# A change to a kernel

A Trainium2 kernel in raw Bass. Each change is traced through the code before it is run; then its result is given, and at the end why.

## The inputs

From the reference program:

~~~python
kernel_name = 'mk_vit_tower_d2_tok_img768_r4_d709d2'
~~~

The reference program's inputs, by name, type and shape:

~~~text
x: float32 [64, 3, 64, 64]
L0_tok_gamma: float32 [3840]
L0_tok_beta: float32 [3840]
L0_tok_W: float32 [3840, 192]
L0_tok_b: float32 [192]
L0_attn_qkv_w: float32 [576, 192]
L0_attn_qkv_b: float32 [576]
L0_attn_out_w: float32 [192, 192]
L0_attn_out_b: float32 [192]
L0_ffn_router_w: float32 [192, 8]
L0_ffn_router_b: float32 [8]
L0_ffn_w1: float32 [8, 192, 288]
L0_ffn_b1: float32 [8, 288]
L0_ffn_w2: float32 [8, 288, 192]
L0_ffn_b2: float32 [8, 192]
L1_attn_ln1_w: float32 [192]
L1_attn_ln1_b: float32 [192]
L1_attn_ln2_w: float32 [192]
L1_attn_ln2_b: float32 [192]
L1_attn_decay: float32 [192]
L1_attn_first: float32 [192]
L1_attn_Wk_a: float32 [192, 192]
L1_attn_Wv_a: float32 [192, 192]
L1_attn_Wr_a: float32 [192, 192]
L1_attn_Wo_a: float32 [192, 192]
L1_attn_Wk_f: float32 [768, 192]
L1_attn_Wv_f: float32 [192, 768]
L1_attn_Wr_f: float32 [192, 192]
L1_ffn_Wg: float32 [8, 192]
L1_ffn_bg: float32 [8]
L1_ffn_Wqkv: float32 [576, 192]
L1_ffn_bqkv: float32 [576]
L1_ffn_Wproj: float32 [192, 192]
L1_ffn_bproj: float32 [192]
L1_ffn_A: float32 [8, 16, 192]
L1_ffn_ba: float32 [8, 16]
L1_ffn_Bm: float32 [8, 576, 16]
L1_ffn_bb: float32 [8, 576]
~~~

## The kernel

This version passes the check below. Parts that the changes do not touch are left out, as marked.

~~~python
from contextlib import ExitStack
import numpy as np
from concourse import mybir
F32 = mybir.dt.float32
F16 = mybir.dt.float16
ALU = mybir.AluOpType
ACT = mybir.ActivationFunctionType
AX = mybir.AxisListType.X
P = 128
C = 192
CB = C - P
SEQ = 16
NT = 8
TOK = NT * P
HALF = TOK // 2
# ... lines 16 to 19 left out
E = 8
# ... lines 21 to 40 left out
R_OUT, R_RT, R_PJ, R_GT, R_N = 0, C, C + E, 2 * C + E, 2 * C + 2 * E
LATE = {}
# ... lines 43 to 48 left out
EARLY = {"qkv0": 0, "out0": 3 * C, "router": 4 * C}
# ... lines 50 to 63 left out
class Fills:
    def __init__(self):
        self.bank, self.before, self.done, self.release = {}, {}, {}, {}
        self.latest, self.count, self.total = {}, {}, 0
    def add(self, name, bank=None, by=None, at=None, counted=True):
        if bank is None:
            bank = self.total % 8
        self.bank[name] = bank
        self.before[name] = self.latest.get(bank)
        self.latest[bank] = name
        if by == "order":
            self.release[name] = None
            return
        by = by or f"bank_free{bank}"
        self.count[by] = at or self.count.get(by, 0) + 1
        self.release[name] = (by, self.count[by])
        if counted:
            self.total += 1
            self.done[name] = self.total
def plan_fills():
    f = Fills()
    def busy(name):
        f.add(("busy", name), by="order")
    def gated(hf):
        busy(("ce", hf))
        f.add(("ce", hf))
        f.add(("la", hf), by="hw_ready", at=2 * hf + 1)
    def norm(phase, pairs=range(4)):
        for pr in pairs:
            if phase.startswith("mix"):
                f.add(("x", phase, pr), by="xf_ready")
            else:
                f.add(("x", phase, pr), by="x_ready", at=4 * PHASES.index(phase) + pr + 1)
    for t in range(NT + 1):
        if t < NT:
            f.add(("tokT", t, 0))
            f.add(("tokT", t, 1), by="tokx_ready")
# ... lines 101 to 106 left out
    def attention(a):
        for step, hf in ATTENTION_ORDER:
            if a == 0 and (step, hf) == ("st", 0):
                norm("attn0", (3,))
                busy("st")
            if a == 1 and (step, hf) == ("values1", 0):
                gated(1)
            if a == 1 and (step, hf) == ("st", 0):
# ... lines 115 to 118 left out
                norm("moe", (0, 1))
            if (step, hf) in (("pt", 1), ("pj", 1)) or a == 1 and step == "qkv":
                busy((step, a, hf))
            if step == "qkv":
                for s in SLOTS:
                    f.add(("qkv", a, hf, s[0]), by="qkv_ready")
            elif step in ("values0", "values1"):
# ... lines 126 to 134 stand in the diff
            for n, _, _ in unit_chunks(u):
                f.add(("h", n), bank=n % 4, by="gelu_ready")
            if u == 0:
                f.add(("x", "moe", 2), bank=4, by="x_ready", at=7)
                f.add(("x", "moe", 3), bank=5, by="x_ready", at=8)
                f.add(("busy", "router0"), bank=6, by="order")
                f.add("router0", bank=6)
        if u:
            for pr in range(2):
                f.add(("y", u - 1, pr), bank=4 + 2 * ((u - 1) % 2) + pr)
            if u == 2:
                for hf in range(2):
                    f.add(("ct", hf), bank=4 + hf, by="ct_ready")
            if u == UNITS - 1:
                for pr in range(2):
                    f.add(("x", "mix1", pr), bank=pr, by="xf_ready")
# ... lines 151 to 153 left out
    def kvr(*names):
        for name in names:
            f.add(name, by="kvr_ready")
# ... lines 157 to 161 left out
    for b in range(3):
        for i in range(2):
            f.add(("gap", b, i), by="gap_read")
        if b == 0:
            kvr(("k", 2))
        for i in range(3):
            f.add(("over", b, i), by="ew_ready")
# ... lines 169 to 174 left out
    for pr in range(4):
# ... lines 176 to 180 left out
    for m in range(6):
        if m == 3:
            norm("mix2", (2, 3))
        f.add(("kf", 0, m), by="relu_ready")
    for pr in range(2):
        f.add(("r", 0, pr), by="tanh_ready")
    for m in range(6):
        f.add(("kf", 1, m), by="relu_ready")
    for pr in range(2):
        f.add(("kv", 0, pr))
    for pr in range(2):
        f.add(("r", 1, pr), by="tanh_ready")
    for pr in range(2):
# ... lines 194 to 200 left out
ATTENTION_ORDER = (("qkv", 0), ("st", 0), ("values0", 0), ("s", 0), ("values1", 0), ("qkv", 1), ("pt", 0), ("ot", 0),
                   ("st", 1), ("pj", 0), ("values0", 1), ("s", 1), ("values1", 1), ("pt", 1), ("ot", 1), ("pj", 1))
# ... lines 203 to 206 left out
def build(nc, tok_x, tok_w, tok_wh, tok_g, tok_bt, tok_b, early, moe1, moe2, moe_b2, late, full, cols, rows, consts,
          out):
    f = plan_fills()
    with ExitStack() as ctx:
        def sb(name, shape, dt=F32):
            return ctx.enter_context(nc.sbuf_tensor(name, shape, dt))
        def sem(name):
            return ctx.enter_context(nc.semaphore(name))
# ... lines 215 to 243 left out
        T_WORDS = 6144
        T = sb("T", [P, T_WORDS])
        BW = HALF + 1
        RW = 3 * BW
        R = sb("R", [P, 14 * RW])
        Q = sb("Q", [P, 6144])
# ... lines 250 to 255 stand in the diff
        tok_in = [R[:, 8192 + 960 * i:8192 + 960 * (i + 1)] for i in range(3)]
        tx_n = [R[:, 1024 * i:1024 * i + 1024] for i in range(2)]
        tx_f = [R[:, 2048 + 1024 * i:3072 + 1024 * i].rearrange("p (k n) -> p k n", k=8) for i in range(2)]
        wf = R[:, 4096:4096 + 1536].rearrange("p (k n) -> p k n", k=8)
        gbt = R[:, 7168:7168 + 64]
        scaled = R[:, 14080:14080 + 3 * 5 * C].rearrange("p (k s n) -> p k s n", k=3, s=5)
        raw_early = R[:, 12416:12416 + 2 * EARLY_N].rearrange("p (k n) -> p k n", k=2)
        KAbd = R[:, 0:4096].bitcast(F16).rearrange("p (l s n) -> p l s n", l=2, s=SH)
        KVBbd = R[:, 4096:6144].bitcast(F16).rearrange("p (l s n) -> p l s n", l=2, s=SH)
        VAbd = R[:, 6144:10240].bitcast(F16).rearrange("p (l s n) -> p l s n", l=2, s=SH)
        VA = R[:, 12288:16384].bitcast(F16).rearrange("p (l s n) -> p l s n", l=2, s=SH)
        VB = R[:, 10240:11264].bitcast(F16).rearrange("p (l s n) -> p l s n", l=2, s=SH // 2)
        M1 = 2304
        raw_m1a = T[:, 0:M1]
        raw_m1b = T[:, M1:2 * M1]
        raw_m2 = T[:, 0:NCH * C]
        m1a = R[:, 16384:16384 + M1].bitcast(F16).rearrange("p (l n) -> p l n", l=2)
        m1b = R[:, 16384 + M1:16384 + 2 * M1].bitcast(F16).rearrange("p (l n) -> p l n", l=2)
        m2 = sb("m2", [P, 2, NCH * C], F16)
        def qv(at, n):
            return Q[:, at:at + n].bitcast(F16)
# ... lines 277 to 286 stand in the diff
        ge = [Q[:, 512 * i:512 * i + 512] for i in range(3)]
        hgh = [Q[:, 1536 + 512 * i:1792 + 512 * i].bitcast(F16) for i in range(6)]
        hgl = [Q[:, 1792 + 512 * i:2048 + 512 * i].bitcast(F16) for i in range(6)]
        ctT = Q[0:E, 4608:5632]
        sy_ah = Q[:, 0:512].bitcast(F16)
        sy_al = Q[:, 512:1024].bitcast(F16)
        sy_bh = Q[:, 1024:1280].bitcast(F16)
        sy_bl = Q[:, 1280:1536].bitcast(F16)
        sy_hi = (sy_ah[:, 0:HALF], sy_bh, sy_ah[:, HALF:TOK])
        sy_lo = (sy_al[:, 0:HALF], sy_bl, sy_al[:, HALF:TOK])
        kfr = [Q[:, 1536 + 512 * i:2048 + 512 * i] for i in range(2)]
        kfs = [R[:, 512 * i:512 + 512 * i] for i in range(2)]
        kfh = Q[:, 3072:4608].bitcast(F16).rearrange("p (m n) -> p m n", m=6)
        kfl = Q[:, 4608:6144].bitcast(F16).rearrange("p (m n) -> p m n", m=6)
        kfh = (kfh, R[:, 8192:9728].bitcast(F16).rearrange("p (m n) -> p m n", m=6))
        kfl = (kfl, R[:, 9728:11264].bitcast(F16).rearrange("p (m n) -> p m n", m=6))
        tr_ = R[:, 2048:2048 + 4 * 2 * C].rearrange("p (r n) -> p r n", r=4)
        uu = R[:, 6144:6144 + 4 * C].rearrange("p (r n) -> p r n", r=2)
        xt_f = {n: v.rearrange("p (r t k n) -> p r t k n", r=4, t=2, k=2)
                for n, v in (("mix1", R[:, 4 * RW:4 * RW + 2048]), ("mix2", R[:, 4096:6144]))}
        EV = Q[:, 2048:2048 + 3 * HALF]
        crep1 = R[:, 19456:20480].rearrange("p (t n) -> p t n", t=NT)
        ceF = R[:, 16384:17408]
        hwF = R[:, 17408:17920]
        hw_hi = R[:, 17920:18432].bitcast(F16)
        hw_lo = R[:, 18432:18944].bitcast(F16)
        cstack = R[:, 18944:19456].bitcast(F16)
        r_ = [R[:, RW * i:RW * (i + 1)] for i in range(14)]
# ... lines 315 to 328 left out
        act_step = sem("act_step")
# ... lines 330 to 335 left out
        hi_ready = sem("hi_ready")
# ... lines 337 to 343 left out
        qkv_ready = sem("qkv_ready")
        bd_ready = sem("bd_ready")
        st_ready = sem("st_ready")
        v_act_ready = sem("v_act_ready")
        v_dve_ready = sem("v_dve_ready")
        smax_ready = sem("smax_ready")
        gmax_ready = sem("gmax_ready")
# ... lines 351 to 357 stand in the diff
        gelu_ready = sem("gelu_ready")
        hp_ready = sem("hp_ready")
        kvr_ready = sem("kvr_ready")
        mx_ready = sem("mx_ready")
        gap_read = sem("gap_read")
        prod_ready = sem("prod_ready")
        re_ready = sem("re_ready")
# ... lines 365 to 371 left out
        xf_ready = sem("xf_ready")
        relu_ready = sem("relu_ready")
        sq_ready = sem("sq_ready")
        kf_ready = sem("kf_ready")
        tanh_ready = sem("tanh_ready")
        ce_ready = sem("ce_ready")
        hw_ready = sem("hw_ready")
# ... lines 379 to 385 stand in the diff
        moe_pieces = []
        for a in range(0, M1, 576):
            moe_pieces.append((raw_m1a[:, a:a + 576], m1a[:, 0, a:a + 576], m1a[:, 1, a:a + 576], WS))
        for a in range(0, M1, 576):
            moe_pieces.append((raw_m1b[:, a:a + 576], m1b[:, 0, a:a + 576], m1b[:, 1, a:a + 576], WS))
        for a in range(0, NCH * C, 576):
            moe_pieces.append((raw_m2[:, a:a + 576], m2[:, 0, a:a + 576], m2[:, 1, a:a + 576], WS))
# ... lines 393 to 405 left out
        def _(sp):
# ... lines 407 to 426 left out
            sp.wait_ge(act_step, 2)
# ... lines 428 to 441 left out
        def _(pool):
# ... lines 443 to 454 left out
            def low_part(n, raw, hi, lo):
                pool.wait_ge(whi, n + 1)
                nc.gpsimd.tensor_tensor(lo, raw, hi, ALU.subtract).then_inc(wlo, 1)
# ... lines 458 to 533 left out
        def _(act):
            hn = [0]
            def filled(name):
                act.wait_ge(psum_filled, f.done[name])
            def x_high(phase, pairs_=range(4)):
                for pr in pairs_:
                    name = ("x", phase, pr)
                    filled(name)
                    nc.scalar.activation(X_hi[:, 2 * pr:2 * pr + 2],
                                         bank(name).rearrange("p (t k n) -> p t k n", t=2, k=2),
                                         ACT.Copy).then_inc(hi_ready, 1)
                    hn[0] += 1
            def tok_norm(t):
                act.wait_ge(nbias_ready, t + 1)
                x, n, s_, b = tok_in[t % 3], tx_n[t % 2], rstd[:, t:t + 1], nbias[:, t % 2:t % 2 + 1]
                nc.scalar.activation(n[:, 0:FEAT], x, ACT.Identity, scale=s_, bias=b).then_inc(tokn_ready, 1)
# ... lines 550 to 560 left out
            nc.scalar.activation(wf[:, 6], raw_wh[:, 0], ACT.Copy, scale=gbt[:, 30:31]).then_inc(act_step, 1)
            nc.scalar.activation(wf[:, 7], raw_wh[:, 1], ACT.Copy, scale=gbt[:, 31:32]).then_inc(act_step, 1)
            tok_norm(1)
            for t in range(NT):
                for i in range(2):
# ... lines 566 to 569 left out
                    nc.scalar.activation(tx_f[t % 2][:, 4 * i:4 * i + 4, :], bank(name), ACT.Copy).then_inc(
# ... lines 571 to 573 left out
                if t == 0:
                    act.wait_ge(loaded["cols"], 48)
                    nc.scalar.activation(col16[:], col[:], ACT.Copy, scale=WS).then_inc(cols_ready, 1)
                    act.wait_ge(loaded["consts"], 16)
                    nc.scalar.activation(id16[:], K[:, K_ID:K_ID + P], ACT.Copy).then_inc(cols_ready, 1)
                    act.wait_ge(const_ready, 1)
                    for a, b, s_ in ((R_OUT, C, WS * WS), (R_RT, E, WS), (R_PJ, C, WS * WS), (R_GT, E, WS)):
                        nc.scalar.activation(row2[0:1, a:a + b], rowr[:, a:a + b], ACT.Copy,
                                             scale=s_).then_inc(cols_ready, 1)
                if t in (1, 2):
                    act.wait_ge(loaded["early"], 16)
                    w = (early_a, early_b)[t - 1]
                    nc.scalar.activation(w[:, 0, :], raw_early[:, t - 1], ACT.Copy, scale=WS).then_inc(wearly, 1)
                if t in (4, 6):
                    x_high("attn0", (t // 2 - 2,))
            def high_part(raw, hi, lo, scale):
                nc.scalar.activation(hi, raw, ACT.Copy, scale=scale).then_inc(act_step, 1)
                ast[0] += 1
                nc.scalar.activation(raw, raw, ACT.Copy, scale=scale).then_inc(whi, 1)
            ast = [2]
            def x_high_affine(phase, pairs_):
                for pr in pairs_:
                    act.wait_ge(xf_ready, xf[0] + 1)
                    xf[0] += 1
                    nc.scalar.activation(X_hi[:, 2 * pr:2 * pr + 2], xt_f[phase][:, pr], ACT.Copy).then_inc(hi_ready, 1)
                    hn[0] += 1
            xf = [0]
            def attention(a, before, spare=lambda step: None):
                cb = C_QB0 if a == 0 else C_QB1
                def values(hf, hl):
                    for g in (1, 3):
                        name = ("va", a, hf, hl, g)
                        filled(name)
                        nc.scalar.activation(VA[:, hl, 8 * g:8 * g + 8, :],
                                             bank(name).bitcast(F16).rearrange("p (s n) -> p s n", s=8),
                                             ACT.Copy).then_inc(v_act_ready, 1)
                    name = ("vb", a, hf, hl)
                    filled(name)
                    nc.scalar.activation(VB[:, hl], bank(name).bitcast(F16).rearrange("p (s n) -> p s n", s=16),
                                         ACT.Copy).then_inc(v_act_ready, 1)
                for step, hf in ATTENTION_ORDER:
                    if (step, hf) in before:
                        before[step, hf]()
                    if step == "qkv":
# ... lines 618 to 620 left out
                        for i, (s, o, m) in enumerate(SLOTS):
                            name = ("qkv", a, hf, s)
                            filled(name)
                            nc.scalar.activation(pairs[s][0:m, 0, :], bank(name)[0:m], ACT.Identity,
                                                 bias=col16[0:m, cb + i:cb + i + 1]).then_inc(hi_ready, 1)
                            hn[0] += 1
                    elif step in ("values0", "values1"):
                        values(hf, int(step[-1]))
                    elif step == "s":
                        for pr in range(2):
                            act.wait_ge(smax_ready, 2 * (2 * a + hf) + pr + 1)
                            nc.scalar.activation(SM[:, pr], SM[:, pr], ACT.Exp).then_inc(exp_ready, 1)
                    elif step == "pt":
                        for pr in range(2):
                            name = (step, a, hf, pr)
                            filled(name)
                            nc.scalar.activation(PT[:, 0, pr], bank(name)[:, 0:3 * P].rearrange("p (k n) -> p k n", k=3),
                                                 ACT.Copy).then_inc(hi_ready, 1)
# ... lines 639 to 650 stand in the diff
            spare_pieces = {("qkv", 0): 3, ("st", 0): 5, ("ot", 0): 1, ("st", 1): 2, ("pt", 1): 2,
                            ("ot", 1): 1}
            def moe_high(step):
                for _ in range(spare_pieces.get(step, 0)):
                    if mp[0] < NM:
                        if mp[0] in (0, N1):
                            act.wait_ge(loaded["moe"], 16 if mp[0] == 0 else 32)
                        high_part(*moe_pieces[mp[0]])
                        mp[0] += 1
            attention(0, {("st", 0): lambda: x_high("attn0", (3,)), ("pj", 1): lambda: x_high("moe", (0, 1))}, moe_high)
# ... lines 661 to 669 left out
            for u in range(UNITS):
                for n, c, slot in unit_chunks(u):
                    filled(("h", n))
# ... lines 673 to 675 left out
                    nc.scalar.activation(ge[n % 3], bank(("h", n)), ACT.Gelu, bias=b,
                                         scale=1.0 / WS).then_inc(act_step, 1)
                    ast[0] += 1
                    if u >= 2:
                        filled(("y", u - 2, 1))
                    nc.scalar.activation(hgh[slot], bank(("h", n)), ACT.Gelu, bias=b,
                                         scale=1.0 / WS).then_inc(gelu_ready, 1)
# ... lines 683 to 686 left out
                if u == 3:
                    for hf in range(2):
                        name = ("ct", hf)
                        filled(name)
                        nc.scalar.activation(ctT[:, HALF * hf:HALF * (hf + 1)], bank(name)[0:E],
                                             ACT.Copy).then_inc(ct_ready, 1)
# ... lines 693 to 699 left out
            def kvr(*names):
                for name in names:
                    n, block = name
                    dst, fn, sc = {"k": (rK, ACT.Copy, 1 / WS), "v": (rV, ACT.Copy, 1 / WS),
                                   "r": (rT, ACT.Tanh, 0.5 / WS)}[n]
                    filled(name)
                    nc.scalar.activation(start(dst, block), bank(name), fn, scale=sc).then_inc(kvr_ready, 1)
            def decays(b):
                dec = C_DECB if b == 1 else C_DECA
                for i, (e1, e2) in enumerate(((start(E1f, b), start(E2f, b)), (start(E1b, b), start(E2b, b)))):
                    name = ("gap", b, i)
                    filled(name)
                    nc.scalar.activation(e2, bank(name), ACT.Relu, bias=col[:, dec:dec + 1]).then_inc(act_step, 1)
# ... lines 713 to 715 left out
                    act.wait_ge(act_step, ast[0])
# ... lines 717 to 719 left out
            def weights(b):
                fir = C_FIRB if b == 1 else C_FIRA
                for i, e in enumerate((start(Mf, b), start(Mb, b, 1), start(rK, b))):
# ... lines 723 to 725 left out
                    nc.scalar.activation(e, bank(name), ACT.Exp, bias=u).then_inc(ew_ready, 1)
            def sy_high(b):
                act.wait_ge(sy_ready, 2 * b + 1)
                nc.scalar.activation(sy_hi[b], start(E1b, b), ACT.Copy).then_inc(hi_ready, 1)
# ... lines 730 to 744 left out
            def ffn_high(hf):
                for m in range(6):
# ... lines 747 to 752 left out
                    nc.scalar.activation(kfh[hf][:, m], kfr[m % 2], ACT.Square).then_inc(hi_ready, 1)
# ... lines 754 to 764 left out
            def gate_exp(hf):
                act.wait_ge(gmax_ready, 2 + hf)
                ts = slice(4 * hf, 4 * hf + 4)
                nc.scalar.activation(gat[:, 1, ts], gat[:, 1, ts], ACT.Exp).then_inc(exp_ready, 1)
            def gated(hf):
                sl = slice(HALF * hf, HALF * (hf + 1))
                name = ("ce", hf)
                filled(name)
                nc.scalar.activation(ceF[:, sl], bank(name), ACT.Copy).then_inc(ce_ready, 1)
                nc.scalar.activation(cstack[0:E, sl], bank(name)[0:E], ACT.Copy).then_inc(act_step, 1)
                nc.scalar.activation(cstack[64:64 + E, sl], bank(name)[0:E], ACT.Copy).then_inc(hi_ready, 1)
                ast[0] += 1
                act.wait_ge(hw_ready, 2 * hf + 1)
                nc.scalar.activation(hw_hi[:, sl], hwF, ACT.Copy).then_inc(hi_ready, 1)
# ... lines 779 to 785 left out
        def _(dve):
# ... lines 787 to 794 left out
            def filled(name):
                dve.wait_ge(psum_filled, f.done[name])
# ... lines 797 to 800 left out
            def next_high():
                hn[0] += 1
                dve.wait_ge(hi_ready, hn[0])
# ... lines 804 to 883 left out
            def x_low(phase, pairs_=range(4)):
                for pr in pairs_:
# ... lines 886 to 889 left out
                    V.tensor_tensor(X_hi[64:P, 2 * pr:2 * pr + 2, 1], b[64:P, :, 1], X_hi[64:P, 2 * pr:2 * pr + 2, 1],
                                    ALU.subtract).then_inc(x_ready, 1)
            def x_affine(phase, pairs_):
                wa, wb, ba, bb = {"mix1": (C_LN1WA, C_LN1WB, C_LN1BA, C_LN1BB),
                                  "mix2": (C_LN2WA, C_LN2WB, C_LN2BA, C_LN2BB)}[phase]
                for pr in pairs_:
                    name = ("x", phase, pr)
                    filled(name)
                    b = bank(name).rearrange("p (t k n) -> p t k n", t=2, k=2)
                    V.tensor_scalar(xt_f[phase][:, pr, :, 0], b[:, :, 0], col[:, wa:wa + 1], col[:, ba:ba + 1],
                                    ALU.mult, ALU.add).then_inc(dve_step, 1)
                    chain[0] += 1
                    V.tensor_scalar(xt_f[phase][:, pr, :, 1], b[:, :, 1], col[:, wb:wb + 1], col[:, bb:bb + 1],
                                    ALU.mult, ALU.add).then_inc(xf_ready, 1)
            def x_affine_low(phase, pairs_):
                for pr in pairs_:
                    next_high()
                    x = xt_f[phase]
                    V.tensor_tensor(X_lo[:, 2 * pr:2 * pr + 2], x[:, pr, :, 0], X_hi[:, 2 * pr:2 * pr + 2, 0],
                                    ALU.subtract)
                    V.tensor_tensor(X_hi[64:P, 2 * pr:2 * pr + 2, 1], x[64:P, pr, :, 1],
                                    X_hi[64:P, 2 * pr:2 * pr + 2, 1], ALU.subtract).then_inc(x_ready, 1)
            def attention(a, after_pair):
                cb = C_QB0 if a == 0 else C_QB1
                def low(hf, i):
# ... lines 915 to 917 left out
                    V.scalar_tensor_tensor(pairs[s][0:m, 1, :], bank(name)[0:m], col16[0:m, cb + i:cb + i + 1],
                                           pairs[s][0:m, 0, :], ALU.add, ALU.subtract).then_inc(qkv_ready, 1)
# ... lines 920 to 927 left out
                def softmax_in(hf, pr):
                    name = ("s", a, hf, pr)
                    filled(name)
# ... lines 931 to 940 left out
                    V.tensor_tensor(SM[:, pr], SM[:, pr], smx[:, pr, 0][:, :, None].broadcast_to([P, 2 * NH, SEQ]),
                                    ALU.subtract).then_inc(smax_ready, 1)
# ... lines 943 to 948 left out
                                    ALU.mult).then_inc(p_ready, 1)
                def values(hf, hl):
                    for g in (0, 2):
                        name = ("va", a, hf, hl, g)
                        filled(name)
                        V.tensor_copy(VA[:, hl, 8 * g:8 * g + 8, :],
                                      bank(name).bitcast(F16).rearrange("p (s n) -> p s n", s=8)).then_inc(v_dve_ready, 1)
# ... lines 956 to 963 stand in the diff
                        V.tensor_reduce(ST[:, pr, 0:2], bank(name).rearrange("p (t l n) -> p t n l", t=2, l=2), AX,
                                        ALU.add).then_inc(st_ready, 1)
                        name = ("st", a, hf, 2 * pr + 1)
                        filled(name)
                        two_columns(ST[:, pr, 2], bank(name)[:, 0:2 * P]).then_inc(st_ready, 1)
                def probabilities_low(hf):
                    for pr in range(2):
                        name = ("pt", a, hf, pr)
                        next_high()
# ... lines 973 to 989 stand in the diff
                        name = ("pj", a, hf, pr)
                        filled(name)
                        t = 4 * hf + 2 * pr
                        V.scalar_tensor_tensor(H[:, t:t + 2],
                                               bank(name)[:, 0:2 * C].rearrange("p (t n) -> p t n", t=2),
                                               1.0 / (WS * WS), H[:, t:t + 2], ALU.mult,
# ... lines 996 to 1044 left out
            def gate_logits(name, tiles):
                nt = tiles.stop - tiles.start
                filled(name)
# ... lines 1048 to 1053 left out
                V.tensor_tensor(g[:, 1], g[:, 0], gsum[:, 0, tiles][:, :, None].broadcast_to(small),
                                ALU.subtract).then_inc(gmax_ready, 1)
# ... lines 1056 to 1078 left out
            for t in range(NT):
# ... lines 1080 to 1088 left out
                if t == 2:
                    dve.wait_ge(cols_ready, 6)
                    for a, b, s in ((R_OUT, C, WS * WS), (R_RT, E, WS), (R_PJ, C, WS * WS), (R_GT, E, WS)):
                        V.scalar_tensor_tensor(row2[32:33, a:a + b], rowr[:, a:a + b], s, row2[0:1, a:a + b], ALU.mult,
                                               ALU.subtract).then_inc(cols_ready, 1)
                if t in (4, 5):
                    w = (early_a, early_b)[t - 4]
                    dve.wait_ge(wearly, t - 3)
                    V.scalar_tensor_tensor(w[:, 1], raw_early[:, t - 4], WS, w[:, 0], ALU.mult,
                                           ALU.subtract).then_inc(early_low, 1)
# ... lines 1099 to 1115 left out
            for u in range(UNITS + 1):
                if u == UNITS:
                    x_affine_low("mix1", (0, 1))
                if u < UNITS:
                    for n, _, slot in unit_chunks(u):
                        dve.wait_ge(gelu_ready, n + 1)
                        V.tensor_tensor(hgl[slot], ge[n % 3], hgh[slot], ALU.subtract).then_inc(hp_ready, 1)
# ... lines 1123 to 1208 left out
            def outputs(b):
# ... lines 1210 to 1221 left out
                V.tensor_tensor(sy_lo[b], start(E1b, b), sy_hi[b], ALU.subtract).then_inc(sy_ready, 1)
# ... lines 1223 to 1238 left out
            def ffn_low(hf):
                for m in range(6):
# ... lines 1241 to 1247 left out
                    V.tensor_tensor(kfl[hf][:, m], kfs[m % 2], kfh[hf][:, m], ALU.subtract).then_inc(kf_ready, 1)
# ... lines 1249 to 1272 left out
            def gated(hf):
                sl = slice(HALF * hf, HALF * (hf + 1))
                name = ("ce", hf)
                next_high()
                V.tensor_tensor(cstack[32:32 + E, sl], bank(name)[0:E], cstack[0:E, sl],
                                ALU.subtract).then_inc(bank_free[f.bank[name]], 1)
# ... lines 1279 to 1286 left out
                V.tensor_tensor(hw_lo[:, sl], hwF, hw_hi[:, sl], ALU.subtract).then_inc(hw_ready, 1)
# ... lines 1288 to 1292 left out
        def _(pe):
            T_ = nc.tensor
            def free(name):
                if f.before[name] and f.release[f.before[name]]:
                    by, count = f.release[f.before[name]]
                    pe.wait_ge(readers[by], count)
            def busy(name, n):
                free(("busy", name))
                for _ in range(n):
                    mm(bank(("busy", name)), early_a[:, 0, 512:640], early_a[:, 0, 0:512], True, True)
            def mm(o, w, x, start, stop):
                return T_.matmul(o, w, x, start=start, stop=stop, skip_group_check=True)
# ... lines 1305 to 1307 left out
            def beta(chunks):
                b = bank("beta")[:, 0:C]
                for k in chunks:
                    pe.wait_ge(tokw_in[min(k, 6)], 16)
                    for s in range(5 if k < 6 else 1):
                        w = raw_w[:, k, s] if k < 6 else raw_wh[:, k - 6]
                        c = 32 + (5 * k + s if k < 6 else 24 + k)
                        last = mm(b, gbt[:, c:c + 1].broadcast_to([P, P]), w, (k, s) == (3, 0), k == 7)
# ... lines 1316 to 1325 left out
            def tok_product(t):
                name = ("tok", t)
                pe.wait_ge(tokx_ready, t + 1)
                if t == 0:
                    pe.wait_ge(tokw_ready, 1)
                    pe.wait_ge(act_step, 2)
# ... lines 1332 to 1334 left out
                for k in range(8):
                    last = mm(o, tx_f[t % 2][:, k], wf[:, k], k == 0, k == 7)
                last.then_inc(psum_filled, 1)
            xc = [0]
            def turn(phase, pairs_=range(4)):
                for pr in pairs_:
# ... lines 1341 to 1344 left out
                    for j in range(2):
# ... lines 1346 to 1348 left out
                        T_.transpose(o[:, j, 1], x[:, j, CB:C], ident)
                    for j in range(2):
                        last = T_.transpose(o[0:CB, j, 1], x[:, j, P:C], ident)
                    last.then_inc(psum_filled, 1)
            def by_rows(o, wa, wb, col0, m, hf, more=()):
                xa, xb = X_hi[:, 4 * hf:4 * hf + 4, 0], X_hi[:, 4 * hf:4 * hf + 4, 1]
                xl = X_lo[:, 4 * hf:4 * hf + 4]
                s = slice(col0, col0 + m)
                mm(o, wa[:, 0, s], xa, True, False)
                mm(o, wa[:, 0, s], xl, False, False)
                mm(o, wa[:, 1, s], xa, False, False)
                mm(o, wb[:, 0, s], xb, False, False)
# ... lines 1361 to 1368 stand in the diff
                if bias is not None:
                    mm(o, ones[:], row2[:, bias:bias + (s.stop - s.start)], False, False)
                return mm(o, b, wb[:, 1, s], False, True)
            def attention(a, x_pairs, before):
                wa, wb = (early_a, early_b) if a == 0 else (late_a, late_b)
                def qkv(hf):
                    c0 = 0 if a == 0 else LATE["qkv1"]
                    if x_pairs:
                        pe.wait_ge(x_ready, x_pairs + 2 * hf)
                    for i, (s, o, m) in enumerate(SLOTS):
# ... lines 1379 to 1381 left out
                        if a == 1:
                            pe.wait_ge(hw_ready, 2 * hf + 2)
                            sl = slice(HALF * hf, HALF * (hf + 1))
                            bh, bl = fullp[:, 0, FW + o:FW + o + m], fullp[:, 1, FW + o:FW + o + m]
                            bb = fullp[0:72, 0, FW + 576 + o:FW + 576 + o + m]
                            more = ((bh, hw_hi[:, sl]), (bh, hw_lo[:, sl]), (bl, hw_hi[:, sl]), (bb, cstack[0:72, sl]))
                        by_rows(bank(name)[0:m], wa, wb, c0 + o, m, hf, more).then_inc(psum_filled, 1)
                def columns(g, s, images):
                    n = 16 * min(images, 8 - s)
                    return slice(16 * g, 16 * g + n), slice(16 * s, 16 * s + n)
                def scores(hf):
# ... lines 1393 to 1397 left out
                    for pr in range(2):
                        name = ("st", a, hf, 2 * pr)
                        free(name)
                        for t in (2 * pr, 2 * pr + 1):
                            k = t % 2
                            oa = bank(name)[:, 2 * P * k:2 * P * (k + 1)].rearrange("p (l n) -> p l n", l=2)
                            for s in range(8):
# ... lines 1405 to 1407 left out
                                mm(oa[:, :, o], KAbd[:, 0, g], qa[:, :, q], True, False)
                                last = mm(oa[:, 0, ol], KAbd[:, 1, g], qa[:, 0, ql], False, True)
                        last.then_inc(psum_filled, 1)
                        name = ("st", a, hf, 2 * pr + 1)
                        free(name)
                        ob = [bank(name)[CB * k:CB * k + CB, 0:2 * P].rearrange("p (l n) -> p l n", l=2) for k in range(2)]
                        for s in range(8):
                            for k in range(2):
                                g = 16 * pr + 8 * k + s
                                q, o = columns(g, s, near)
                                mm(ob[k][:, :, o], KVBbd[0:CB, 0, g], qb[0:CB, :, q], True, False)
                            for k in range(2):
                                g = 16 * pr + 8 * k + s
                                ql, ol = columns(g, s, far)
                                last = mm(ob[k][:, 0, ol], KVBbd[0:CB, 1, g], qb[0:CB, 0, ql], False, True)
                        last.then_inc(psum_filled, 1)
                def values(hf, hl):
# ... lines 1425 to 1435 left out
                    for i in range(16):
                        for k in range(2):
                            g = 16 * (i // 8) + 8 * k + i % 8
                            last = T_.transpose(o[CB * k:CB * k + CB, CB * i:CB * i + CB], KVBbd[64:P, hl, g],
                                                id16[64:P, 64:P])
                    last.then_inc(psum_filled, 1)
                def turn_scores(hf):
                    for pr in range(2):
                        name = ("s", a, hf, pr)
                        free(name)
                        pe.wait_ge(st_ready, 4 * (2 * a + hf) + 2 * pr + 2)
# ... lines 1447 to 1449 left out
                def turn_probabilities(hf):
                    for pr in range(2):
                        name = ("pt", a, hf, pr)
# ... lines 1453 to 1458 left out
                def outputs(hf):
# ... lines 1460 to 1463 left out
                    for pr in range(2):
                        pe.wait_ge(pt_ready, 2 * n0 + pr + 1)
                        oa, ob = [], []
                        for k in range(2):
                            name = ("ot", a, hf, 2 * pr + k)
# ... lines 1469 to 1471 left out
                            for s in range(8):
# ... lines 1473 to 1475 left out
                                mm(oa[k][:, :, o], VA[:, 0, g], PT[:, :, pr, k, q], True, False)
                                mm(oa[k][:, 0, ol], VA[:, 1, g], PT[:, 0, pr, k, ql], False, True)
                        for s in range(8):
# ... lines 1479 to 1481 left out
                            for k, r in ((0, slice(0, CB)), (1, slice(CB, P))):
                                mm(ob[k][0:CB, :, o], VB[r, 0, i], PT[r, :, pr, 2, q], True, False)
                            for k, r in ((0, slice(0, CB)), (1, slice(CB, P))):
                                last = mm(ob[k][0:CB, 0, ol], VB[r, 1, i], PT[r, 0, pr, 2, ql], False, True)
                                if s == 7:
                                    last.then_inc(psum_filled, 1)
                def project(hf):
                    c1 = EARLY["out0"] if a == 0 else LATE["proj"]
                    for pr in range(2):
# ... lines 1491 to 1500 stand in the diff
                        before[step, hf]()
                    if (step, hf) in (("pt", 1), ("pj", 1)):
                        busy((step, a, hf), 7 if a == 0 or step == "pj" else 16)
                    if a == 1 and step == "qkv":
                        busy((step, a, hf), 13 if hf else 8)
                    if step == "qkv":
                        qkv(hf)
                    elif step == "st":
                        scores(hf)
                    elif step in ("values0", "values1"):
                        values(hf, int(step[-1]))
                    elif step == "s":
                        turn_scores(hf)
                    elif step == "pt":
                        turn_probabilities(hf)
                    elif step == "ot":
# ... lines 1517 to 1519 left out
            def router(name, tiles, wa, wb, at, bias):
                free(name)
                for i, t in enumerate(tiles):
                    last = by_tokens(bank(name)[:, E * i:E * i + E], X_hi[:, t, 0], X_lo[:, t], X_hi[:, t, 1],
                                     wa, wb, slice(at, at + E), bias)
# ... lines 1525 to 1537 left out
            def first_scores():
                turn("attn0", (3,))
                busy("st", 20)
            attention(0, 2, {("st", 0): first_scores, ("pj", 1): lambda: turn("moe", (0, 1))})
            pe.wait_ge(x_ready, 6)
            pe.wait_ge(wlo, N1)
            for u in range(UNITS + 1):
# ... lines 1545 to 1553 left out
                if u:
                    v = u - 1
                    q = v // 4
                    r = slice(32 * (v % 4), 32 * (v % 4) + 32)
                    terms = [(r, 4 + q % 2, 2 * E + q % 2)] + [(slice(0, P), s_, c) for n, c, s_ in unit_chunks(v)[-2:]]
# ... lines 1559 to 1585 left out
                    if u % E == 0:
                        pe.wait_ge(ct_ready, 2)
# ... lines 1588 to 1824 left out
~~~

## The check

Each version is built for the chip and then run in the instruction-level simulator with its race detector on. The run must end, and the outputs must be finite and agree with the reference within bounds. A version can fail by a data race, a semaphore race, a deadlock, NaN or inf, wrong values, a read of memory that it has not written, or a refusal by the build. The simulator fills memory that was never written with NaN and refuses most reads of bytes that still belong to an earlier tile.

## Change 1, to the kernel above

~~~diff
--- before.py
+++ after.py
@@ -126,9 +126,12 @@
                 for g in range(4):
                     f.add(("va", a, hf, int(step[-1]), g), by="v_dve_ready" if g % 2 == 0 else "v_act_ready")
                 f.add(("vb", a, hf, int(step[-1])), by="v_act_ready")
+            elif step == "ot":
+                for i in range(4):
+                    f.add(("ot", a, hf, i), by="ot_ready", at=2 * (2 * a + hf) + i // 2 + 1)
             else:
-                for i in range(4 if step in ("st", "ot") else 2):
-                    f.add((step, a, hf, i), by={"st": "st_ready", "pt": "pt_ready", "ot": "os_ready"}.get(step))
+                for i in range(4 if step == "st" else 2):
+                    f.add((step, a, hf, i), by={"st": "st_ready", "pt": "pt_ready"}.get(step))
     attention(0)
     for u in range(UNITS + 1):
         if u < UNITS:
@@ -250,6 +253,10 @@
         PS = ctx.enter_context(nc.psum_tensor("PS", [P, 8, 512], F32))
         def bank(name):
             return PS[:, f.bank[name], :]
+        def output_banks(a, hf, pr):
+            b = f.bank["ot", a, hf, 2 * pr]
+            assert f.bank["ot", a, hf, 2 * pr + 1] == b + 1
+            return PS[:, b:b + 2, :].rearrange("p t (k l n) -> p t k l n", k=2, l=2)
         Z = T[:, 0:NT * C].rearrange("p (t n) -> p t n", t=NT)
         raw_w = T[:, 0:5760].rearrange("p (k s n) -> p k s n", k=6, s=5)
         raw_wh = T[:, 5760:6144].rearrange("p (k n) -> p k n", k=2)
@@ -277,10 +284,10 @@
         pairs = {"QA": qv(0, 512), "KA": qv(512, 512), "VA": qv(1024, 512), "KVB": qv(1536, 512), "QB": qv(2048, 512)}
         pairs = {k: v.rearrange("p (l n) -> p l n", l=2) for k, v in pairs.items()}
         ST = Q[:, 2560:3328].rearrange("p (r k n) -> p r k n", r=2, k=3)
-        OS = Q[:, 2560:3584].rearrange("p (t k n) -> p t k n", t=4, k=2)
         SM = Q[:, 3584:4352].rearrange("p (r h j) -> p r h j", r=2, j=SEQ)
         PT = Q[:, 4352:5120].bitcast(F16).rearrange("p (l r k n) -> p l r k n", l=2, r=2, k=3)
         O_hi = Q[:, 5376:5888].bitcast(F16).rearrange("p (t k n) -> p t k n", t=4, k=2)
+        O_cross = R[:, 11264:11776].bitcast(F16).rearrange("p (t k n) -> p t k n", t=4, k=2)
         O_lo = Q[:, 5888:6144].bitcast(F16).rearrange("p (t n) -> p t n", t=4)
         smx = sb("smx", [P, 2, 3, 2 * NH])
         ranks = [v.rearrange("p (l t e f) -> p l t e f", l=2, t=NT, e=E) for v in (Q[:, 5120:6144], R[:, 20480:21504])]
@@ -351,7 +358,7 @@
         exp_ready = sem("exp_ready")
         p_ready = sem("p_ready")
         pt_ready = sem("pt_ready")
-        os_ready = sem("os_ready")
+        cross_ready = sem("cross_ready")
         ot_ready = sem("ot_ready")
         gate_ready = sem("gate_ready")
         ct_ready = sem("ct_ready")
@@ -379,7 +386,7 @@
         h_ready = sem("h_ready")
         readers = {"tokx_ready": tokx_ready, "x_ready": x_ready, "xf_ready": xf_ready, "qkv_ready": qkv_ready,
                    "st_ready": st_ready, "v_dve_ready": v_dve_ready, "v_act_ready": v_act_ready, "pt_ready": pt_ready,
-                   "os_ready": os_ready, "ct_ready": ct_ready, "gelu_ready": gelu_ready,
+                   "ot_ready": ot_ready, "ct_ready": ct_ready, "gelu_ready": gelu_ready,
                    "kvr_ready": kvr_ready, "gap_read": gap_read, "ew_ready": ew_ready, "relu_ready": relu_ready, "tanh_ready": tanh_ready, "hw_ready": hw_ready}
         readers.update({f"bank_free{i}": bank_free[i] for i in range(8)})
         block = ctx.enter_context(nc.Block())
@@ -639,12 +646,12 @@
                             hn[0] += 1
                     elif step == "ot":
                         for pr in range(2):
-                            act.wait_ge(os_ready, 4 * (2 * a + hf) + 2 * pr + 2)
+                            filled(("ot", a, hf, 2 * pr + 1))
                             ts = slice(2 * pr, 2 * pr + 2)
-                            nc.scalar.activation(O_hi[:, ts, 0], OS[:, ts, 0], ACT.Copy).then_inc(act_step, 1)
-                            ast[0] += 1
-                            nc.scalar.activation(O_hi[0:CB, ts, 1], OS[0:CB, ts, 1], ACT.Copy).then_inc(hi_ready, 1)
+                            o = output_banks(a, hf, pr)
+                            nc.scalar.activation(O_hi[:, ts], o[:, :, :, 0], ACT.Copy).then_inc(hi_ready, 1)
                             hn[0] += 1
+                            nc.scalar.activation(O_cross[:, ts], o[:, :, :, 1], ACT.Copy).then_inc(cross_ready, 1)
                     spare((step, hf))
             x_high("attn0", (2,))
             mp = [0]
@@ -956,8 +963,6 @@
                 def two_columns(dst, src):
                     return V.tensor_reduce(dst, src.rearrange("p (l n) -> p n l", l=2), AX, ALU.add)
                 def scores_sum(hf):
-                    if 2 * a + hf:
-                        dve.wait_ge(ot_ready, 2 * (2 * a + hf))
                     for pr in range(2):
                         name = ("st", a, hf, 2 * pr)
                         filled(name)
@@ -973,17 +978,13 @@
                         v = bank(name)[:, 0:3 * P].rearrange("p (k n) -> p k n", k=3)
                         V.tensor_tensor(PT[:, 1, pr], v, PT[:, 0, pr], ALU.subtract).then_inc(pt_ready, 1)
                 def outputs_low(hf):
-                    for i in range(4):
-                        name = ("ot", a, hf, i)
-                        filled(name)
-                        b = bank(name)
-                        two_columns(OS[:, i, 0], b[:, 0:2 * P])
-                        two_columns(OS[0:CB, i, 1], b[0:CB, 2 * P:4 * P]).then_inc(os_ready, 1)
                     for pr in range(2):
                         next_high()
+                        dve.wait_ge(cross_ready, 2 * (2 * a + hf) + pr + 1)
                         sl = slice(2 * pr, 2 * pr + 2)
-                        V.tensor_tensor(O_lo[:, sl], OS[:, sl, 0], O_hi[:, sl, 0], ALU.subtract)
-                        V.tensor_tensor(O_hi[64:P, sl, 1], OS[0:CB, sl, 1], O_hi[0:CB, sl, 1],
+                        o = output_banks(a, hf, pr)
+                        V.tensor_tensor(O_lo[:, sl], o[:, :, 0, 0], O_hi[:, sl, 0], ALU.subtract)
+                        V.tensor_tensor(O_hi[64:P, sl, 1], o[0:CB, :, 1, 0], O_hi[0:CB, sl, 1],
                                         ALU.subtract).then_inc(ot_ready, 1)
                 def project(hf):
                     for pr in range(2):
@@ -1361,8 +1362,11 @@
                 for w, x in more:
                     mm(o, w, x, False, False)
                 return mm(o, wb[:, 1, s], xb, False, True)
-            def by_tokens(o, ah, al, b, wa, wb, s, bias=None, start=True):
+            def by_tokens(o, ah, al, b, wa, wb, s, bias=None, start=True, cross=None):
                 mm(o, ah, wa[:, 0, s], start, False)
+                if cross is not None:
+                    mm(o, cross[:, 0], wa[:, 0, s], False, False)
+                    mm(o, cross[0:CB, 1], wb[0:CB, 0, s], False, False)
                 mm(o, al, wa[:, 0, s], False, False)
                 mm(o, ah, wa[:, 1, s], False, False)
                 mm(o, b, wb[:, 0, s], False, False)
@@ -1491,10 +1495,12 @@
                         name = ("pj", a, hf, pr)
                         free(name)
                         pe.wait_ge(ot_ready, 2 * (2 * a + hf) + pr + 1)
+                        pe.wait_ge(cross_ready, 2 * (2 * a + hf) + pr + 1)
                         for j in range(2):
                             t = 2 * pr + j
                             last = by_tokens(bank(name)[:, C * j:C * j + C], O_hi[:, t, 0], O_lo[:, t], O_hi[:, t, 1],
-                                             wa, wb, slice(c1, c1 + C), R_OUT if a == 0 else R_PJ)
+                                             wa, wb, slice(c1, c1 + C), R_OUT if a == 0 else R_PJ,
+                                             cross=O_cross[:, t])
                         last.then_inc(psum_filled, 1)
                 for step, hf in ATTENTION_ORDER:
                     if (step, hf) in before:
~~~

### Trace

1. The hunks, in order.
 - `plan_fills`: "ot" fills are released by `ot_ready` at `2*(2a+hf)+i//2+1`, not by `os_ready`.
 - `output_banks`: a view over two adjacent PSUM banks, with an assertion on adjacency.
 - Buffers: `OS` (Q 2560:3584) goes; `O_cross` at R 11264:11776 arrives, fp16 `[P,4,2,128]`.
 - Semaphores: `os_ready` becomes `cross_ready`; `readers` gets `ot_ready`.
 - ScalarE "ot": two activations per pair straight from PSUM, to `O_hi[:, ts]` and `O_cross[:, ts]`.
 - VectorE `scores_sum`: a wait on `ot_ready` goes.
 - VectorE `outputs_low`: the reductions into `OS` go; the subtractions read PSUM.
 - `by_tokens`: two extra matmuls with `cross`.
 - `project`: one more wait, and `cross` is passed.

2. Release counts. VectorE increments `ot_ready` once per pair, two per (a, hf), eight in all. For a=0 hf=0 the four fills get 1, 1, 2, 2; for a=0 hf=1 3, 3, 4, 4; for a=1 hf=1 7, 7, 8, 8. Both banks of a pair are last read by the instruction carrying that increment or earlier. Does `ot_ready` also cover ScalarE's reads? VectorE runs `next_high()` and `dve.wait_ge(cross_ready, 2 * (2 * a + hf) + pr + 1)` before the subtractions, so both activations completed. Closed.

3. Adjacent banks. `bank = self.total % 8`. Inside attention 0, from the first qkv fill as offset 0: qkv 0-4, x 5, st 6-9, values0 10-14, s 15-16, values1 17-21, qkv(1) 22-26, pt 27-28, ot 29-32. Then st 33-36, pj 37-38, values0 39-43, s 44-45, values1 46-50, pt 51-52, ot 53-56; `busy` adds do not advance the total. Offsets 29 and 53 are equal modulo 8, so both halves use the same four banks. Whether a pair straddles bank 7 and 0 depends on the starting total, whose adds at 101-106 and around a=1 are left out. The assertion would stop the build in that case; no printed line shows that it does.

4. ScalarE reads. `filled(("ot", a, hf, 2 * pr + 1))` waits on the later fill of the pair. TensorE issues k=0's last matmul before k=1's, and the Trainium skill's TensorE page states that matmuls complete in program order, so the even bank is filled as well. The source `o[:, :, :, 0]` has steps 512, 256, 1 and shape `[128,2,2,128]`, matching `O_hi[:, ts]`. The skill's advanced-details page allows one instruction to read several PSUM banks. Destinations are SBUF fp16. Legal.

5. The upper half of k=1. TensorE writes `ob[k][0:CB]` only, so partitions 64-127 of columns 256-511 hold older contents, while the new activations read all 128 partitions. Could that be unwritten, or overflow fp16? Earlier users of the banks for hf=0 are offsets 21 (vb of values1), 22, 23, 24 (qkv f32 fills): written, and the qkv values are ordinary scaled projections. For hf=1 they are 45 (s), 46, 47, 48 (va of values1). Vb and va are fp16 pairs, which read as fp32 take their exponent from the upper fp16. An fp16 of 7.5 or more would read as at least 65536 and become inf.

6. Which values are they? `values1` transposes `KVBbd[64:P, hl, g]` with hl=1, the low residual written with `ALU.subtract`, around 2^-11 of the value. An fp16 near 0.03 has pattern about 0x2800, which as fp32 is about 1e-14. So the stale words are tiny and finite. The s fill's columns are scores; any columns past 384 fall back through pj (384 columns) and the half-written ot to the vb at offset 21, also low residuals. Finite.

7. Are the stale results used? `O_hi[64:P, sl, 1]` is overwritten by VectorE after `next_high()`, before `ot_ready` lets TensorE read. `O_cross[64:P, :, 1]` is never read, since the matmul takes `cross[0:CB, 1]`. The rubbish goes nowhere.

8. PSUM bank conflicts. ScalarE finishes the cross read of pair pr before VectorE reads those banks. ScalarE on pair 1 meanwhile touches two other banks. TensorE's refill of a pair (pj at offsets 37-38 over 29-30) waits on `ot_ready`. VectorE's subtractions have one PSUM and one SBUF input each, which the PSUM page permits.

9. Removed wait in `scores_sum`. It protected `ST` (Q 2560:3328) from readers of `OS`, which no longer exists. Does `ST` still need it against `turn_scores` reading the previous half? `filled(("st", a, 1, 0))` is reached only after TensorE's in-order "s" transposes of half 0. Across a=0 to a=1 the same chain holds, and the MoE matmuls reading Q come before the a=1 st fills on TensorE.

10. `O_cross` memory. `VB` ends at 11264, `VA` begins at 12288, `VAbd` ends at 10240, `tok_in` ends at 11072, `kfl` ends at 11264, `raw_early` begins at 12416: no printed attention buffer overlaps. `r_[7]` spans 10773-12312, but it belongs to the mixing between the two attentions; VB writes of attention 1 overlap it too and precede `O_cross` on ScalarE. Mixing after attention 0 depends on residuals that follow `pj`, hence on TensorE having read `O_cross`. Views in left-out lines cannot be checked.

11. Reuse across halves. ScalarE writes half 1's `O_cross` and `O_hi` after the ot(1) fill; TensorE issues pj(0) before it, and its completion order places those reads earlier. VectorE's half-0 write of `O_hi[64:P]` is covered by pj(0)'s `ot_ready` wait.

12. Counts. Per pair ScalarE gives one `hi_ready` with `hn[0] += 1`, and VectorE takes one `next_high()`. The removed `act_step` increment leaves with its `ast[0] += 1`. `cross_ready` has one ScalarE producer, so nothing can substitute an increment. No cycle: ScalarE waits only on TensorE, VectorE on ScalarE, TensorE on both for pj.

13. Arithmetic. Before, output = column l=0 plus l=1. Now O_hi+O_lo carry l=0, and `O_cross` carries l=1, which is V_hi times P_lo. It is about 2^-11 of the main term, so an fp16 rounding of it is negligible. `cross[:, 0]` meets `wa[:, 0]` and `cross[0:CB, 1]` meets `wb[0:CB, 0]`; K matches at 128 and 64. The omitted cross times weight-low term is second order. The new matmuls lie inside the group, start False.

14. Weighing. The riskiest new access is the full-partition read of half-written ot banks; it closes because the previous contents are finite and `O_hi[64:P, sl, 1]` is rewritten before `ot_ready`. What remains open is bank adjacency and hidden views of R. The forecast is a pass.

Verdict before the run: it passes the check (chance of passing: 82 in 100).

### Result

The version passed the check. It also gave the right result on a Trainium2 chip.

## Why change 1 passed

A near version failed with a data race:

~~~text
PsumBankConflict: PSUM bank conflict (core 0): DVE READ(PS) and the earlier Activation READ(PS) both use PSUM bank 1, partitions 0-31, and nothing orders them: the earlier instruction is Activation instruction #91 and engine DVE is only synchronized with Activation instructions through #90.
Prior Instruction I-539 : ACT Activation out=[dt.float16@R_set+22528:[[43092, 128], [1, 512]]] in=[dt.float32@PS_set+640:[[4096, 128], [256, 4], [1, 128]], 0, 1, 0] func=ActivationFunctionType.Copy  update:S[cross_ready]++1
[cut]
~~~

From that version to this one:

~~~diff
--- before.py
+++ after.py
@@ -981,4 +981,5 @@
                     for pr in range(2):
                         next_high()
+                        dve.wait_ge(cross_ready, 2 * (2 * a + hf) + pr + 1)
                         sl = slice(2 * pr, 2 * pr + 2)
                         o = output_banks(a, hf, pr)
~~~

The easiest place to break is the sharing of the two output banks. ScalarE now reads them twice per pair, for `O_hi[:, ts]` and then for `O_cross[:, ts]`, and VectorE reads the same banks in its subtractions. `next_high()` covers only the first activation, because the second increments `cross_ready`, not `hi_ready`. The line that closes the gap is `dve.wait_ge(cross_ready, 2 * (2 * a + hf) + pr + 1)`.

The near version differs by that line alone. Its message names the ScalarE read with `update:S[cross_ready]++1`, starting at PS word 640, which is bank 1 plus 128 words, and writing R at fp16 element 22528, which is `O_cross` for pair 0 (11264 times 2). VectorE was synchronized only through instruction #90, likely the `O_hi` activation, while the cross copy is #91. The VectorE instruction is not named; likely it is the `O_lo` subtraction.

The deciding rule is in the message and in the Trainium skill's PSUM page: two engines on one bank and one 32-partition quadrant at the same time collide, reads against reads included. On a chip the page reports error 1004 and mostly wrong data for colliding readers. The near version on a chip: not run.

The same wait also lets `ot_ready` release the banks to TensorE after both ScalarE reads.

The trace in hindsight. The forecast was right. Step 2 decided it by quoting the `cross_ready` wait, and step 8 applied it to the bank conflict, the fault of the near version.



The result settles step 3's doubt: the adjacency assertion held at build, and the message's bank 1 fits offset 29 if that read is attention 0, half 0. It also settles that the hidden R views in step 10 cause no failure in the check.

Steps 3, 5 and 6 rested on left-out lines: the starting total, the rows each qkv slot writes, and the transposes that fill the `va` banks. The finite stale contents were therefore argued from partial evidence, though step 7's printed overwrite and `cross[0:CB, 1]` keep them out of the result.

To carry over. When a change makes a second engine read PSUM directly, check that the other engine waits on the last of that engine's reads of the bank, not just the first, even when both only read.
